# A change to a kernel

A Trainium2 kernel in raw Bass. Each change is traced through the code before it is run; then its result is given, and at the end why.

## The inputs

From the reference program:

~~~python
kernel_name = 'mk_decoder_postln_d2_seqx_r4_792e1f'
~~~

The reference program's inputs, by name, type and shape:

~~~text
x: float32 [8, 256, 256]
ctx_768: float32 [8, 256, 192]
L0_attn_W_qkv: float32 [256, 768]
L0_attn_b_qkv: float32 [768]
L0_attn_W_vconv: float32 [256, 3]
L0_xattn_Wv: float32 [128, 256]
L0_xattn_bv: float32 [128]
L0_xattn_Wt: float32 [128, 192]
L0_xattn_bt: float32 [128]
L0_ffn_w1_w: float32 [1024, 256]
L0_ffn_w1_s: float32 [1024]
L0_ffn_w2_w: float32 [1024, 256]
L0_ffn_w2_s: float32 [1024]
L0_ffn_h1_w: float32 [1024, 1024]
L0_ffn_h1_s: float32 [1024]
L0_ffn_h2_w: float32 [1024, 1024]
L0_ffn_h2_s: float32 [1024]
L0_ffn_w3_w: float32 [256, 1024]
L0_ffn_w3_s: float32 [256]
L1_attn_Wqkv: float32 [768, 256]
L1_attn_bqkv: float32 [768]
L1_attn_Wout: float32 [256, 256]
L1_attn_bout: float32 [256]
L1_attn_proj: float32 [16, 16, 64]
L1_xattn_Wq: float32 [256, 256]
L1_xattn_bq: float32 [256]
L1_xattn_Wk: float32 [192, 256]
L1_xattn_bk: float32 [256]
L1_xattn_Wv: float32 [192, 256]
L1_xattn_bv: float32 [256]
L1_xattn_Wo: float32 [256, 256]
L1_xattn_bo: float32 [256]
L1_ffn_gate_w: float32 [256, 8]
L1_ffn_w1: float32 [8, 256, 1024]
L1_ffn_b1: float32 [8, 1024]
L1_ffn_w2: float32 [8, 1024, 256]
L1_ffn_b2: float32 [8, 256]
~~~

## The kernel

This version passes the check below. Parts that the changes do not touch are left out, as marked.

~~~python
from contextlib import ExitStack
import numpy as np
import concourse.bass as bass
from concourse import mybir
F32 = mybir.dt.float32
F32R = mybir.dt.float32r
U32 = mybir.dt.uint32
ALU = mybir.AluOpType
ACT = mybir.ActivationFunctionType
AX = mybir.AxisListType
P = 128
B, S, D = 8, 256, 256
DC = 192
TT = S // P
NT = B * TT
KC = D // P
CK = DC // 2
HID = 1024
FC = HID // P
NH, DH, M = 16, 16, 64
NE = 8
SB = 512
NSB = B * S // SB
BPS = SB // S
EPS_LN = 1e-5
DELTA = 1e-6
CLAMP = 10000.0
MASKED = -3.0e38
VW = 34
# ... lines 30 to 35 stand in the diff
    def do(self, instruction, after=(), signal=None):
        if signal is None:
            self.count += 1
            signal = (self.sem, 1, self.count)
        self.queue.append((list(after), instruction, signal))
        return (signal[0], signal[2])
    def quiet(self, instruction, after=()):
        self.queue.append((list(after), instruction, None))
    def last(self):
        return (self.sem, self.count)
    def play(self, eng):
        seen = {}
        for after, instruction, signal in self.queue:
            for sem, value in after:
                if value > seen.get(id(sem), 0):
                    eng.wait_ge(sem, value)
                    seen[id(sem)] = value
            made = instruction(eng)
            if signal is not None:
                made.then_inc(signal[0], signal[1])
class Turns:
    def __init__(self, buffers, after=()):
        self.free = [(b, list(after)) for b in buffers]
    def take(self):
        return self.free.pop(0)
    def give(self, buffer, readers):
# ... lines 62 to 67 stand in the diff
        def sem(name):
            return ctx.enter_context(nc.semaphore(name))
        def sb(name, shape, dt=F32, scope=ctx, side="left"):
            return scope.enter_context(nc.sbuf_tensor(name, shape, dt, side=side))
        pe, act, dve, pool = (Engine(sem(f"s_{n}")) for n in ("pe", "act", "dve", "pool"))
        sp = Engine(None)
        out_sem = sem("s_out")
        banks = Turns([ctx.enter_context(nc.psum_tensor(f"bank{i}", [P, 512], F32)) for i in range(8)])
        loads = {}
        def load(name, dst, src, after=()):
            if name not in loads:
                loads[name] = [sem(f"l_{name}"), 0]
            loads[name][1] += 16
            return sp.do(lambda e: e.dma_start(dst, src), after, (loads[name][0], 16, loads[name][1]))
        def matmuls(terms, after=()):
            n = len(terms)
            for i, (o, st, mv) in enumerate(terms):
                def mm(e, o=o, st=st, mv=mv, i=i):
                    return e.matmul(o, st, mv, start=(i == 0), stop=(i == n - 1))
                if i < n - 1:
                    pe.quiet(mm, after if i == 0 else ())
                else:
                    tok = pe.do(mm, after if i == 0 else ())
            return tok
        def product(o, pairs, after=()):
            terms = []
            for (sh, sl), (mh, ml) in pairs:
                terms += [(o, sl, mh), (o, sh, ml), (o, sh, mh)]
            return matmuls(terms, after)
        def transposes(bank, parts, after=()):
            for i, (dst, src) in enumerate(parts):
                n = src.shape[0]
                fn = lambda e, dst=dst, src=src, n=n: e.transpose(dst, src, ident[0:n, 0:n])
                if i < len(parts) - 1:
                    pe.quiet(fn, after if i == 0 else ())
                else:
                    tok = pe.do(fn, after if i == 0 else ())
            return tok
        def act_do(o, i, func, after=(), **kw):
            return act.do(lambda e: e.activation(o, i, func, **kw), after)
        def tt(eng, o, x, y, op, after=()):
            return eng.do(lambda e: e.tensor_tensor(o, x, y, op), after)
        def ts(eng, o, x, s1, s2, op0, op1=None, after=()):
            if op1 is None:
                return eng.do(lambda e: e.tensor_scalar(o, x, s1, s2, op0), after)
            return eng.do(lambda e: e.tensor_scalar(o, x, s1, s2, op0, op1), after)
        def stt(o, x, s, y, op0, op1, after=(), **kw):
            return dve.do(lambda e: e.scalar_tensor_tensor(out=o, in0=x, scalar=s, in1=y, op0=op0, op1=op1, **kw),
                          after)
        def copy(eng, o, i, after=()):
            return eng.do(lambda e: e.tensor_copy(o, i), after)
        def f(ap):
            return ap.bitcast(F32)
        def split_bank(hi, lo, bank_ap, after):
            t_hi = act_do(hi, bank_ap, ACT.Identity, after)
            t_lo = tt(dve, lo, bank_ap, f(hi), ALU.subtract, [*after, t_hi])
            return [t_hi, t_lo]
        def split_biased(parts, after):
            for hi, lo, ps, bias in parts:
                t_hi = act_do(hi, ps, ACT.Identity, after, bias=bias)
            for hi, lo, ps, bias in parts:
                t_lo = stt(lo, ps, bias, f(hi), ALU.add, ALU.subtract, [*after, t_hi])
            return [t_hi, t_lo]
        def split_dve(hi, lo, x, after):
            t_hi = copy(dve, hi, x, after)
            t_lo = tt(dve, lo, x, f(hi), ALU.subtract, [t_hi])
            return [t_hi, t_lo]
        def split_pool(hi, lo, x, after):
            t_hi = ts(pool, hi, x, 1.0, 0.0, ALU.mult, ALU.add, after=after)
            t_lo = tt(pool, lo, x, f(hi), ALU.subtract, [t_hi])
            return [t_hi, t_lo]
# ... lines 139 to 160 stand in the diff
            c0 = b * S + t * P
            return [(xt_hi[:, c, c0:c0 + P], xt_lo[:, c, c0:c0 + P]) for c in range(KC)]
        x_ready = [None] * B
        xt_ready = [None] * B
        ln_turn = [0]
        def layernorm(b, r, r_ready, xt_readers, last=False):
            i = ln_turn[0] % 2
            ln_turn[0] += 1
            for t in range(TT):
                t_st = dve.do(lambda e, t=t: e.bn_stats(ln_stats[:, i, t, :], r[:, t, :]), r_ready if t == 0 else ())
            for t in range(TT):
                t_mv = dve.do(lambda e, t=t: e.bn_aggr(ln_mv[:, i, t, :], ln_stats[:, i, t, :]), [t_st])
            t_ve = ts(dve, ln_rstd[:, i, :], ln_mv[:, i, :, 1], EPS_LN, None, ALU.add, after=[t_mv])
            t_rs = tt(pool, ln_rstd[:, i, :], ln_rstd[:, i, :], minus_half[:, 0:TT], ALU.pow, [t_ve, t_const])
            yield
            for t in range(TT):
                t_x = ts(dve, x_tok[:, b * TT + t, :], r[:, t, :], ln_mv[:, i, t, 0:1], ln_rstd[:, i, t:t + 1],
                         ALU.subtract, ALU.mult, after=[t_rs])
            x_ready[b] = [t_x]
            if last:
                return
            r_bufs.give(r, [t_x])
            yield
            bank, free = banks.take()
            t_tr = transposes(bank, [(bank[:, c * S + t * P:c * S + (t + 1) * P],
                                      x_tok[:, b * TT + t, c * P:(c + 1) * P])
                                     for c in range(KC) for t in range(TT)], [t_x, t_const, *free])
            hi = xt_hi[:, :, b * S:(b + 1) * S]
            lo = xt_lo[:, :, b * S:(b + 1) * S]
# ... lines 190 to 196 stand in the diff
            raw_view = raw[0:source.shape[0], 0:n].rearrange("p (a b) -> p a b", a=source.shape[1])
            t_l = load(f"staging{i}", raw_view, source, free)
            toks = split(hi, lo, raw_view, [t_l, *after])
            staging_t.give((i, raw), toks)
            return toks
        plan = []
        def at(round_, gen):
            plan.append((round_, len(plan), gen))
        t_ident = load("ident", ident[:, :], a["ident"])
# ... lines 206 to 211 stand in the diff
        wconv = sb("wconv", [P, KC, 3], F32, early)
        t_bc = [load("a_bias", bqkv[:, :], a["A_b"]), load("a_conv", wconv[:, :, :], a["A_wconv"])]
        def load_x(b):
            buf, free = xraw.take()
            t_l = load(f"xT{b % 2}", buf[:, :, :], a["xT"][:, :, b * S:(b + 1) * S], free)
            t_x = load(f"x{b % 2}", x_tok[:, b * TT:(b + 1) * TT, :], a["x"][:, b * TT:(b + 1) * TT, :])
            x_ready[b] = [t_x]
            hi = xt_hi[:, :, b * S:(b + 1) * S]
            lo = xt_lo[:, :, b * S:(b + 1) * S]
            xt_ready[b] = (split_dve if b < 2 else split_pool)(hi, lo, buf[:, :, :], [t_l])
            xraw.give(buf, xt_ready[b])
            return
            yield
        at(0, load_x(0))
        t_wq = []
        def split_wqkv():
            t_wq.extend(weights(split_dve, wqkv[0][:, :, :], wqkv[1][:, :, :], a["A_wqkv"]))
            return
# ... lines 230 to 233 left out
        qa = [[sb(f"qa_{n}{i}", [P, KC, S], F32R, early) for n in ("hi", "lo")] for i in range(2)]
        ka = [[sb(f"ka_{n}{i}", [P, KC, S], F32R, early) for n in ("hi", "lo")] for i in range(2)]
# ... lines 236 to 239 left out
        ctok_t = Turns([[sb(f"ctok_{n}{i}", [P, TT, D], F32R, early) for n in ("hi", "lo")] for i in range(2)])
        sm_t = Turns([sb(f"scoreA{i}", [P, 3 * P], F32, early) for i in range(2)])
        pa_t = Turns([sb(f"probA{i}", [P, 3 * P], F32, early) for i in range(2)])
        pta_t = Turns([[sb(f"probTA_{n}{i}", [P, 3 * P], F32R, early) for n in ("hi", "lo")] for i in range(2)])
# ... lines 244 to 247 left out
        def attention_a(b):
# ... lines 249 to 252 left out
            need = [*xt_ready[b], *t_wq, *t_bc]
            done = []
            for which in range(3):
                bank, free = banks.take()
                for c in range(KC):
                    col = (which * KC + c) * P
                    t_mm = product(bank[:, c * S:(c + 1) * S],
# ... lines 260 to 274 left out
            t_c = []
            for c in range(KC):
                w = [wconv[:, c, j:j + 1] for j in range(3)]
                t_u = ts(pool, uT[:, c, :], vp[:, c, 2:S + 2], w[2], 1.0, ALU.mult, ALU.mult, after=[*t_v, *uc_free])
                t_1 = stt(cT[:, c, :], vp[:, c, 0:S], w[0], uT[:, c, :], ALU.mult, ALU.add, [t_u])
# ... lines 280 to 283 left out
            t_s = product(bank[:, 0:P], [((qh[:, k, 0:P], ql[:, k, 0:P]), (kh[:, k, 0:P], kl[:, k, 0:P]))
                                         for k in range(KC)], [*done[0], *done[1], *free])
            t_s = product(bank[:, P:3 * P], [((qh[:, k, P:S], ql[:, k, P:S]), (kh[:, k, :], kl[:, k, :]))
# ... lines 287 to 353 left out
        wv_b = [sb(f"bwv_{n}", [P, KC, P], F32R, early) for n in ("hi", "lo")]
        wt_b = [sb(f"bwt_{n}", [CK, 2, P], F32R, early) for n in ("hi", "lo")]
        b_bias = sb("b_bias", [P, 2], F32, early)
        t_ones = pool.do(lambda e: e.memset(ones[:, :], 1.0))
# ... lines 358 to 372 left out
        vt_t = Turns([[sb(f"vt_{n}{i}", [P, 2, S], F32R, early) for n in ("hi", "lo")] for i in range(4)])
# ... lines 374 to 438 left out
        def run():
            todo = sorted(plan)
            plan.clear()
            live, r = [], 0
            while todo or live:
                while todo and todo[0][0] <= r:
                    live.append(todo.pop(0)[2])
                live = [g for g in live if next(g, "end") != "end"]
                r += 1
# ... lines 448 to 579 left out
        for v, _ in vpad2_t.free:
# ... lines 581 to 798 left out
        t_d = fence()
        epart = ExitStack()
        sbe = lambda name, shape, dt=F32: sb(name, shape, dt, epart, "right")
# ... lines 802 to 825 left out
        def prelude_e(b):
# ... lines 827 to 831 left out
            for half in range(2):
# ... lines 833 to 848 left out
                toks = [t_m, t_q]
# ... lines 850 to 854 left out
            for half in range(2):
                bank, free = banks.take()
                for j in range(2):
                    n = 2 * half + j
                    t_mm = product(bank[:, j * S:(j + 1) * S],
                                   [((ek[0][:, k, n * P:(n + 1) * P], ek[1][:, k, n * P:(n + 1) * P]),
                                     (cxh[:, k, :], cxl[:, k, :])) for k in range(2)], [*t_cx, *free])
                toks = split_biased([(kh[:, n, :], kl[:, n, :], bank[:, (n % 2) * S:(n % 2 + 1) * S],
# ... lines 863 to 868 left out
            for t in range(TT):
                t_mm = product(bank[:, t * D:(t + 1) * D],
# ... lines 871 to 882 left out
        def head_e(b, h):
            st = state_e[b]
            rows, n = slice(32 * (h % 4), 32 * (h % 4) + 32), h // 4
            qs, (kh, kl) = st["q"], st["k"]
            bank, free = banks.take()
            for t in range(TT):
                o = bank[:, t * S:(t + 1) * S]
                q = qs[rows, n, t * P:(t + 1) * P]
                t_s = matmuls([(o, q, kl[rows, n, :]), (o, q, kh[rows, n, :])], [*st["qk_ready"], *free])
# ... lines 892 to 895 left out
            small, sm_free = sme_t.take()
# ... lines 897 to 899 left out
            t_c = ts(dve, sc[:, :, :], bank[:, :].rearrange("p (t s) -> p t s", t=TT), lim, -lim, ALU.min, ALU.max,
# ... lines 901 to 906 left out
            for t in range(TT):
                t_p = act_do(pr[:, t, :], sc[:, t, :], ACT.Exp, [t_nm, *p_free], scale=scale_e, bias=nmx[:, t:t + 1])
            se_t.give(sc, [t_p])
            sme_t.give(small, [t_p])
            yield
            bank, free = banks.take()
            t_t = transposes(bank, [(bank[:, kt * S + t * P:kt * S + (t + 1) * P], pr[:, t, kt * P:(kt + 1) * P])
                                    for kt in range(TT) for t in range(TT)], [t_p, *free])
            pe_t.give(pr, [t_t])
            (ph, pl), pt_free = pte_t.take()
            both = bank[:, :].rearrange("p (k s) -> p k s", k=TT)
            t_hi = act_do(ph[:, :, :], both, ACT.Identity, [t_t, *pt_free])
            yield
            ready = [t_hi, tt(dve, pl[:, :, :], both, f(ph[:, :, :]), ALU.subtract, [t_hi])]
            banks.give(bank, ready)
            yield
            if h == 0:
                st["accs"] = [banks.take() for _ in range(3)]
            weighted_values(st, h, [(kt, ph[:, kt, :], pl[:, kt, :], slice(0, S)) for kt in range(TT)], ready)
# ... lines 926 to 939 stand in the diff
            yield
# ... lines 941 to 952 stand in the diff
            for t in range(TT):
                t_e = act_do(ex[:, t, :], lg[:, t, :], ACT.Exp, [t_m], bias=small[:, t, 0:1],
                             accum_out=small[:, t, 1:2])
            yield
            t_r = dve.do(lambda e: e.reciprocal(small[:, :, 2], small[:, :, 1]), [t_e])
            for t in range(TT):
                t_g = ts(dve, ex[:, t, :], ex[:, t, :], small[:, t, 2:3], None, ALU.mult, after=[t_r])
            for t in range(TT):
                t_t = dve.do(lambda e, t=t: e.max(top[:, t, :], ex[:, t, :]), [t_g])
# ... lines 962 to 983 stand in the diff
            yield
# ... lines 985 to 995 stand in the diff
            st = state_e[b]
            yield from finish_heads(b, [x for x, _ in st["accs"]], pe.last(), 0.0, eo, t_eo,
                                    st["xb"], st["t_xb"], [st["xt_last"]], route)
        for b in range(B):
            at(max(0, 4 + NH * b - 5), prelude_e(b))
            for h in range(NH):
                at(4 + NH * b + h, head_e(b, h))
            at(4 + NH * b + 4, place(state_e, b, []))
            at(4 + NH * b + NH + 4, finish_e(b))
# ... lines 1005 to 1107 stand in the diff
        def _(e):
            pe.play(e)
        @block.scalar
        def _(e):
            act.play(e)
        @block.vector
        def _(e):
            dve.play(e)
        @block.gpsimd
        def _(e):
            pool.play(e)
        @block.sync
# ... lines 1120 to 1125 stand in the diff
    from concourse.bass_utils import run_bass_kernel_spmd as _run
    g = {k: np.asarray(v) for k, v in inputs.items()}
    def rows(w, n=P):
        return w.reshape(w.shape[0] // n, n, *w.shape[1:]).swapaxes(0, 1)
    def cols(v):
        return v.reshape(-1, P).T
    def wide(v):
        return np.broadcast_to(v, (P, v.shape[0]))
    def slots(w):
        w = w.reshape(*w.shape[:-1], NH, 1, DH)
        return np.broadcast_to(w, (*w.shape[:-2], 2, DH)).reshape(*w.shape[:-3], NH * 2 * DH)
    tri = np.tril(np.ones((P, P), np.float32))
    L0, L1 = "L0_", "L1_"
    w12 = np.stack([g[L0 + "ffn_w1_w"].T.reshape(KC, P, 4, 2, P), g[L0 + "ffn_w2_w"].T.reshape(KC, P, 4, 2, P)])
    w12 = w12.transpose(3, 2, 0, 4, 1, 5).reshape(4, P, CW)
    square = [g[L0 + f"ffn_{n}_w"].T.reshape(FC, P, FC, P).transpose(2, 1, 0, 3).reshape(FC, P, CW) for n in ("h1", "h2")]
    w3 = g[L0 + "ffn_w3_w"].T.reshape(2, 4, P, D).transpose(0, 2, 1, 3).reshape(2, P, CW)
    proj = np.zeros((P, NH // 2, 2, M), np.float32)
# ... lines 1144 to 1146 left out
    laid = {
# ... lines 1148 to 1158 left out
        "A_wconv": rows(g[L0 + "attn_W_vconv"]),
        "B_wv": rows(g[L0 + "xattn_Wv"].T),
        "B_wt": rows(g[L0 + "xattn_Wt"].T, CK),
        "B_b": np.stack([g[L0 + "xattn_bv"], g[L0 + "xattn_bt"]], 1),
        "C_w": np.concatenate([w12, *square, w3]),
        "C_s": np.stack([cols(g[L0 + f"ffn_{n}_s"]) for n in ("w1", "w2", "h1", "h2")], 1),
        "C_s3": wide(g[L0 + "ffn_w3_s"]),
        "D_w": rows(g[L1 + "attn_Wqkv"].T),
        "D_b": cols(g[L1 + "attn_bqkv"][:2 * D]),
        "D_bv": wide(g[L1 + "attn_bqkv"][2 * D:]),
        "D_wo": rows(g[L1 + "attn_Wout"].T),
        "D_bo": wide(g[L1 + "attn_bout"]),
        "D_proj": proj.reshape(P, NH // 2, P),
        "E_wq": rows(slots(g[L1 + "xattn_Wq"])),
        "E_wk": rows(slots(g[L1 + "xattn_Wk"]), CK),
        "E_b": np.concatenate([cols(slots(g[L1 + "xattn_bq"])), cols(slots(g[L1 + "xattn_bk"]))], 1),
        "E_wv": rows(g[L1 + "xattn_Wv"], CK),
        "E_bv": wide(g[L1 + "xattn_bv"]),
# ... lines 1177 to 1190 stand in the diff
    return r.results[0]["out_x"].reshape(B, S, D)
~~~

## The check

Each version is built for the chip and then run in the instruction-level simulator with its race detector on. The run must end, and the outputs must be finite and agree with the reference within bounds. A version can fail by a data race, a semaphore race, a deadlock, NaN or inf, wrong values, a read of memory that it has not written, or a refusal by the build. The simulator fills memory that was never written with NaN and refuses most reads of bytes that still belong to an earlier tile.

## Change 1, to the kernel above

~~~diff
--- before.py
+++ after.py
@@ -30,6 +30,11 @@
 VH = 3
 NVT = -(-NH // VH)
 CW = 1024
+TOPK = 2
+BT = 256
+XPB = B * S // BT
+NBK = (TOPK * B * S - NE) // BT + NE
+NONE = 1 << 20
 class Engine:
     def __init__(self, sem):
         self.sem, self.count, self.queue = sem, 0, []
@@ -62,6 +67,7 @@
         self.free.append((buffer, list(readers)))
 def build(nc, a, out):
     ctx = ExitStack()
+    mid = ExitStack()
     early = ExitStack()
     late = ExitStack()
     with ctx:
@@ -139,22 +145,37 @@
         def fence():
             return [x.last() for x in (pe, act, dve, pool)]
         x_tok = sb("x_tok", [P, NT, D])
-        xt_hi = sb("xt_hi", [P, KC, B * S], F32R)
-        xt_lo = sb("xt_lo", [P, KC, B * S], F32R)
         ident = sb("ident", [P, P])
+        ones = sb("ones", [P, P])
         ln_stats = sb("ln_stats", [P, 2, TT, 6])
         ln_mv = sb("ln_mv", [P, 2, TT, 2])
         ln_rstd = sb("ln_rstd", [P, 2, TT])
         minus_half = sb("minus_half", [P, 4])
-        r_bufs = Turns([sb(f"resid{i}", [P, TT, D]) for i in range(3)])
-        mask_a = sb("mask_a", [P, 3 * P])
-        ones = sb("ones", [P, P])
-        ctx_raw = Turns([(i, sb(f"ctx_raw{i}", [CK, 2, S])) for i in range(2)])
-        ctx_t = Turns([[sb(f"ctx_{n}{i}", [CK, 2, S], F32R) for n in ("hi", "lo")] for i in range(2)])
         gw_raw = sb("gw_raw", [P, KC, NE])
-        gates = sb("gates", [P, NT, NE])
         b2_sb = sb("b2", [NE, D])
         iota8 = sb("iota8", [P, NE])
+        shares = sb("shares", [P, NT, TOPK])
+        before = sb("before", [P, P])
+        seen = sb("seen", [P, NE])
+        codes = sb("codes", [P, NT, TOPK], U32)
+        block_no = sb("block_no", [P, NBK])
+        row_no = sb("row_no", [P, 1])
+        none_t = sb("none", [P, (NE * B * S + BT) // P], U32)
+        xt_hi = sb("xt_hi", [P, KC, B * S], F32R, mid)
+        xt_lo = sb("xt_lo", [P, KC, B * S], F32R, mid)
+        r_bufs = Turns([sb(f"resid{i}", [P, TT, D], F32, mid) for i in range(3)])
+        mask_a = sb("mask_a", [P, 3 * P], F32, mid)
+        ctx_raw = Turns([(i, sb(f"ctx_raw{i}", [CK, 2, S], F32, mid)) for i in range(2)])
+        ctx_t = Turns([[sb(f"ctx_{n}{i}", [CK, 2, S], F32R, mid) for n in ("hi", "lo")] for i in range(2)])
+        x_rows = nc.dram_tensor("x_rows", (B * S, D), F32, kind="Internal").ap()
+        y_rows = nc.dram_tensor("y_rows", (TOPK * B * S, D), F32, kind="Internal").ap()
+        slot_codes = nc.dram_tensor("slot_codes", (NE * B * S + BT, 1), U32, kind="Internal").ap()
+        dram_sems = {}
+        def signal_for(name):
+            if name not in dram_sems:
+                dram_sems[name] = [sem(f"w_{name}"), 0]
+            dram_sems[name][1] += 16
+            return (dram_sems[name][0], 16, dram_sems[name][1])
         def xt(buf, b, c):
             return buf[:, c, b * S:(b + 1) * S]
         def xt_tile(b, t):
@@ -190,7 +211,7 @@
             done = split_bank(hi, lo, bank[:, :].rearrange("p (c t) -> p c t", c=KC), [t_tr, *xt_readers])
             xt_ready[b] = done
             banks.give(bank, done)
-        staging_t = Turns([(i, sb(f"staging{i}", [P, KC * 3 * D])) for i in range(2)])
+        staging_t = Turns([(i, sb(f"staging{i}", [P, KC * 3 * D], F32, mid)) for i in range(2)])
         def weights(split, hi, lo, source, after=()):
             (i, raw), free = staging_t.take()
             n = int(np.prod(source.shape[1:]))
@@ -206,6 +227,13 @@
         t_mask_a = load("mask_a", mask_a[:, :], a["mask_a"])
         t_const = pool.do(lambda e: e.memset(minus_half[:, :], -0.5))
         t_const_ident = t_ident
+        t_rt = [load("gw", gw_raw[:, :, :], a["gate_w"]), load("b2", b2_sb[:, :], a["F_b2"]),
+                load("iota8", iota8[:, :], a["iota8"]), load("before", before[:, :], a["before"]),
+                load("codes", codes[:, :, :], a["codes"]), load("block_no", block_no[:, :], a["block_no"]),
+                load("row_no", row_no[:, :], a["row_no"]), pool.do(lambda e: e.memset(seen[:, :], 0.0))]
+        t_none = pool.do(lambda e: e.memset(none_t[:, :], NONE))
+        t_empty = sp.do(lambda e: e.dma_start(slot_codes.rearrange("(p n) one -> p (n one)", p=P), none_t[:, :]),
+                        [t_none], signal_for("empty"))
         xraw = Turns([sb(f"xraw{i}", [P, KC, S], F32, early) for i in range(2)])
         wqkv = [sb(f"wqkv_{n}", [P, KC, 3 * D], F32R, early) for n in ("hi", "lo")]
         bqkv = sb("bqkv", [P, 6], F32, early)
@@ -926,14 +954,18 @@
             pte_t.give((ph, pl), [pe.last()])
             if h == NH - 1:
                 vpad2_t.give(st["v"], [pe.last()])
-        t_gw = [load("gw", gw_raw[:, :, :], a["gate_w"], t_d), load("b2", b2_sb[:, :], a["F_b2"], t_d),
-                load("iota8", iota8[:, :], a["iota8"], t_d)]
         xtf_t = Turns([sbe(f"xtf{i}", [P, KC, S]) for i in range(1)], t_d)
-        rt_t = Turns([sbe(f"route{i}", [P, TT, 8, NE]) for i in range(2)], t_d)
+        rt_t = Turns([sbe(f"route{i}", [P, TT, 13, NE]) for i in range(2)], t_d)
         gT_t = Turns([sbe("gatesT", [NE, S])], t_d)
-        ridx_t = Turns([sbe(f"ridx{i}", [P, TT, NE], U32) for i in range(2)], t_d)
-        gates_ready = [None] * B
+        ridx_t = Turns([(sbe(f"ridx{i}", [P, TT, NE], U32), sbe(f"slot{i}", [P, TT, TOPK], U32)) for i in range(2)],
+                       t_d)
+        t_seen = [t_rt[-1]]
+        t_codes, t_rows = [], []
         def route(b):
+            t_store = sp.do(lambda e: e.dma_start(
+                x_rows[b * S:(b + 1) * S, :].rearrange("(t p) d -> p t d", p=P), x_tok[:, b * TT:(b + 1) * TT, :]),
+                x_ready[b], signal_for("x_rows"))
+            t_rows.append(t_store)
             xtf, x_free = xtf_t.take()
             t_x = tt(pool, xtf[:, :, :], f(xt_hi[:, :, b * S:(b + 1) * S]), f(xt_lo[:, :, b * S:(b + 1) * S]), ALU.add,
                      [*xt_ready[b], *x_free])
@@ -941,12 +973,14 @@
             bank, free = banks.take()
             for t in range(TT):
                 t_l = matmuls([(bank[:, t * NE:(t + 1) * NE], xtf[:, k, t * P:(t + 1) * P], gw_raw[:, k, :])
-                               for k in range(KC)], [t_x, *t_gw, *free])
+                               for k in range(KC)], [t_x, *t_rt, *free])
             xtf_t.give(xtf, [t_l])
             rt, rt_free = rt_t.take()
-            ridx, ri_free = ridx_t.take()
-            lg, ex, top, oh = rt[:, :, 0, :], rt[:, :, 1, :], rt[:, :, 2, :], rt[:, :, 3:5, :]
-            small, idf = rt[:, :, 5, :], rt[:, :, 6, :]
+            (ridx, slot), ri_free = ridx_t.take()
+            lg, ex, top = rt[:, :, 0, :], rt[:, :, 1, :], rt[:, :, 2, :]
+            oh, ohr = rt[:, :, 3:5, :], rt[:, :, 9:11, :]
+            small, idf, both, share = rt[:, :, 5, :], rt[:, :, 6, :], rt[:, :, 7, :], rt[:, :, 8, :]
+            rank = rt[:, :, 11, :]
             t_c = copy(dve, lg, bank[:, 0:TT * NE].rearrange("p (t e) -> p t e", t=TT), [t_l, *rt_free, *ri_free])
             banks.give(bank, [t_c])
             t_m = dve.do(lambda e: e.tensor_reduce(small[:, :, 0], lg, AX.X, ALU.max, negate=True), [t_c])
@@ -962,22 +996,47 @@
             for t in range(TT):
                 t_i = dve.do(lambda e, t=t: e.max_index(ridx[:, t, :], top[:, t, :], ex[:, t, :]), [t_t])
             t_f = copy(dve, idf, ridx[:, :, :], [t_i])
+            for t in range(TT):
+                for j in range(TOPK):
+                    t_o = ts(dve, oh[:, t, j, :], iota8[:, :], idf[:, t, j:j + 1], None, ALU.is_equal,
+                             after=[t_f, *t_rt])
+            t_b = tt(dve, both, oh[:, :, 0, :], oh[:, :, 1, :], ALU.add, [t_o])
             t_s = tt(dve, small[:, :, 3], top[:, :, 0], top[:, :, 1], ALU.add, [t_t])
             t_s = dve.do(lambda e: e.reciprocal(small[:, :, 3], small[:, :, 3]), [t_s])
-            for j in range(2):
-                t_s = tt(dve, small[:, :, 4 + j], top[:, :, j], small[:, :, 3], ALU.mult, [t_s])
-            for t in range(TT):
-                for j in range(2):
-                    t_o = ts(dve, oh[:, t, j, :], iota8[:, :], idf[:, t, j:j + 1], small[:, t, 4 + j:5 + j],
-                             ALU.is_equal, ALU.mult, after=[t_f, t_s, *t_gw])
-            t_g = tt(dve, gates[:, b * TT:(b + 1) * TT, :], oh[:, :, 0, :], oh[:, :, 1, :], ALU.add, [t_o])
-            rt_t.give(rt, [t_g])
-            ridx_t.give(ridx, [t_g])
-            gates_ready[b] = [t_g]
-            yield
-            bank, free = banks.take()
-            t_t = transposes(bank, [(bank[0:NE, t * P:(t + 1) * P], gates[:, b * TT + t, :]) for t in range(TT)],
+            for t in range(TT):
+                t_s2 = ts(dve, shares[:, b * TT + t, :], top[:, t, 0:TOPK], small[:, t, 3:4], None, ALU.mult, after=[t_s])
+            for t in range(TT):
+                n = b * TT + t
+                t_g = ts(dve, share[:, t, :], oh[:, t, 0, :], shares[:, n, 0:1], None, ALU.mult, after=[t_s2, t_o])
+                t_g = stt(share[:, t, :], oh[:, t, 1, :], shares[:, n, 1:2], share[:, t, :], ALU.mult, ALU.add, [t_g])
+            yield
+            bank, free = banks.take()
+            for t in range(TT):
+                terms = [(bank[:, t * NE:(t + 1) * NE], before[:, :], both[:, t, :]),
+                         (bank[:, t * NE:(t + 1) * NE], ones[:, :], seen[:, :])]
+                terms += [(bank[:, t * NE:(t + 1) * NE], ones[:, :], both[:, u, :]) for u in range(t)]
+                t_k = matmuls(terms, [t_b, *t_seen, t_ones, *free])
+            t_sn = [t_k]
+            for t in range(TT):
+                t_sn = [tt(dve, seen[:, :], seen[:, :], both[:, t, :], ALU.add, [t_b, *t_sn, *t_seen])]
+            t_seen[:] = t_sn
+            for j in range(TOPK):
+                t_p = tt(dve, ohr[:, :, j, :], oh[:, :, j, :], bank[:, 0:TT * NE].rearrange("p (t e) -> p t e", t=TT),
+                         ALU.mult, [t_k])
+            banks.give(bank, [t_p])
+            t_p = dve.do(lambda e: e.tensor_reduce(rank[:, :, 0:TOPK], ohr, AX.X, ALU.add), [t_p])
+            t_p = stt(slot[:, :, :], idf[:, :, 0:TOPK], float(B * S), rank[:, :, 0:TOPK], ALU.mult, ALU.add, [t_p, t_f])
+            for t in range(TT):
+                for j in range(TOPK):
+                    t_sc = pool.do(lambda e, t=t, j=j: e.indirect_dma_start(
+                        slot_codes, bass.IndirectOffsetOnAxis(ap=slot[:, t, j:j + 1], axis=0),
+                        codes[:, b * TT + t, j:j + 1], None), [t_p, t_empty, *t_rt], signal_for("codes"))
+            ridx_t.give((ridx, slot), [t_sc])
+            t_codes[:] = [t_sc]
+            bank, free = banks.take()
+            t_t = transposes(bank, [(bank[0:NE, t * P:(t + 1) * P], share[:, t, :]) for t in range(TT)],
                              [t_g, *free])
+            rt_t.give(rt, [t_t, t_p])
             gT, gT_free = gT_t.take()
             t_c = copy(dve, gT[:, :], bank[0:NE, 0:S], [t_t, *gT_free])
             banks.give(bank, [t_c])
@@ -985,11 +1044,11 @@
             bank, free = banks.take()
             for t in range(TT):
                 t_b = matmuls([(bank[:, t * D:(t + 1) * D], gT[:, t * P:(t + 1) * P], b2_sb[:, :])],
-                              [t_c, *t_gw, *free])
+                              [t_c, *t_rt, *free])
             gT_t.give(gT, [t_b])
             xs = x_tok[:, b * TT:(b + 1) * TT, :]
             t_a = tt(dve, xs, bank[:, :].rearrange("p (t d) -> p t d", t=TT), xs, ALU.add,
-                     [t_b, *x_ready[b], *xt_ready[b]])
+                     [t_b, t_store, *x_ready[b], *xt_ready[b]])
             banks.give(bank, [t_a])
             x_ready[b] = [t_a]
         def finish_e(b):
@@ -1005,103 +1064,209 @@
         run()
         epart.close()
         part.close()
+        mid.close()
         t_e = fence()
         fpart = ExitStack()
         sbf = lambda name, shape, dt=F32: sb(name, shape, dt, fpart, "right")
-        w1r_t = Turns([(i, sbf(f"w1raw{i}", [P, KC, HID])) for i in range(1)], t_e)
-        w2r_t = Turns([(i, sbf(f"w2raw{i}", [P, FC, D])) for i in range(1)], t_e)
+        BR = BT // P
+        PAIR = 2
+        W1C = KC * HID + FC
+        w1r_t = Turns([(i, sbf(f"w1raw{i}", [P, W1C])) for i in range(3)], t_e)
+        w2r_t = Turns([(i, sbf(f"w2raw{i}", [P, FC * D])) for i in range(3)], t_e)
         w1_t = Turns([[sbf(f"w1_{n}{i}", [P, KC, HID], F32R) for n in ("hi", "lo")] for i in range(2)], t_e)
         w2_t = Turns([[sbf(f"w2_{n}{i}", [P, FC, D], F32R) for n in ("hi", "lo")] for i in range(2)], t_e)
-        b1_sb = sbf("b1", [P, NE, FC])
-        t_b1 = load("b1", b1_sb[:, :, :], a["F_b1"], t_e)
-        gf_t = Turns([sbf(f"gf{i}", [P, SB]) for i in range(2)], t_e)
-        gh_t = Turns([[sbf(f"gh_{n}{i}", [P, SB], F32R) for n in ("hi", "lo")] for i in range(4)], t_e)
-        acc_ready = [x_ready[n // TT][0] for n in range(NT)]
-        experts = {}
-        def expert(e_):
-            (i, raw), free = w1r_t.take()
-            t_l = load(f"w1r{i}", raw[:, :, :], a["F_w1"][e_], free)
-            (h1, l1), w_free = w1_t.take()
-            (j, raw2), free2 = w2r_t.take()
-            t_l2 = load(f"w2r{j}", raw2[:, :, :], a["F_w2"][e_], free2)
-            (h2, l2), w2_free = w2_t.take()
-            split = split_dve if e_ == 0 else split_pool
-            t1, t2 = [], []
-            for q in range(4):
-                cols = slice(q * HID // 4, (q + 1) * HID // 4)
-                t1.append(split(h1[:, :, cols], l1[:, :, cols], raw[:, :, cols], [t_l, *w_free]))
-                ks = slice(q * FC // 4, (q + 1) * FC // 4)
-                t2.append(split(h2[:, ks, :], l2[:, ks, :], raw2[:, ks, :], [t_l2, *w2_free]))
-            w1r_t.give((i, raw), t1[-1])
-            w2r_t.give((j, raw2), t2[-1])
-            experts[e_] = ((h1, l1), t1, (h2, l2), t2)
-        ybanks = {}
-        expert(0)
-        def moe_chunk(e_, s, fc):
-            if s == 1 and fc == 0 and e_ + 1 < NE:
-                expert(e_ + 1)
-            (h1, l1), t1, (h2, l2), t2 = experts[e_]
-            cols = slice(s * SB, (s + 1) * SB)
-            need = [t for b in range(s * BPS, (s + 1) * BPS) for t in xt_ready[b]]
-            fcols = slice(fc * P, (fc + 1) * P)
-            bank, free = banks.take()
-            t_mm = product(bank[:, :], [((h1[:, k, fcols], l1[:, k, fcols]), (xt_hi[:, k, cols], xt_lo[:, k, cols]))
-                                        for k in range(KC)], [*need, *t1[fc // 2], *free])
+        xg_t = Turns([(i, sbf(f"xg{i}", [P, BR, D])) for i in range(3)], t_e)
+        xg_split_t = Turns([[sbf(f"xgT_{n}{i}", [P, KC, BT], F32R) for n in ("hi", "lo")] for i in range(2)], t_e)
+        gf_t = Turns([sbf(f"gf{i}", [P, PAIR * BT]) for i in range(2)], t_e)
+        gh_t = Turns([[sbf(f"gh_{n}{i}", [P, PAIR, BT], F32R) for n in ("hi", "lo")] for i in range(3)], t_e)
+        ysb_t = Turns([(i, sbf(f"yblock{i}", [P, BR, D])) for i in range(3)], t_e)
+        counts = sbf("counts", [P, NE])
+        ends = sbf("ends", [P, NE])
+        past = sbf("past", [P, NE])
+        expert_of = sbf("expert_of", [P, NBK])
+        row_stats = sbf("row_stats", [P, 4])
+        row_i = sbf("row_i", [P, 1], U32)
+        wrow_i = sbf("wrow_i", [P, NBK], U32)
+        block_codes = sbf("block_codes", [NBK, BT], U32)
+        block_codes_f = sbf("block_codes_f", [NBK, BT])
+        code_f = sbf("code_f", [P, BR * NBK])
+        token_f = sbf("token_f", [P, BR * NBK])
+        slot_i = sbf("slot_i", [P, BR * NBK], U32)
+        token_i = sbf("token_i", [P, BR * NBK], U32)
+        def gather(name, dst, rows, index, after):
+            if name not in loads:
+                loads[name] = [sem(f"l_{name}"), 0]
+            loads[name][1] += 16
+            return pool.do(lambda e: e.indirect_dma_start(
+                dst, None, rows, bass.IndirectOffsetOnAxis(ap=index, axis=0)), after, (loads[name][0], 16, loads[name][1]))
+        bank, free = banks.take()
+        t_n = matmuls([(bank[:, 0:NE], ones[:, :], seen[:, :])], [*t_seen, t_ones, *free])
+        t_n = copy(dve, counts[:, :], bank[:, 0:NE], [t_n, *t_e])
+        banks.give(bank, [t_n])
+        t_n = ts(dve, ends[:, :], counts[:, :], 0.0, None, ALU.is_gt, after=[t_n])
+        for i in range(1, XPB):
+            t_n = stt(ends[:, :], counts[:, :], float(i * BT), ends[:, :], ALU.is_gt, ALU.add, [t_n])
+        for i in range(1, NE):
+            t_n = tt(dve, ends[:, i:i + 1], ends[:, i:i + 1], ends[:, i - 1:i], ALU.add, [t_n])
+        t_p = ts(dve, past[:, :], ends[:, :], row_no[:, 0:1], None, ALU.is_le, after=[t_n])
+        t_p = dve.do(lambda e: e.tensor_reduce(row_stats[:, 0:1], past[:, :], AX.X, ALU.add), [t_p])
+        t_p = tt(dve, past[:, :], past[:, :], ends[:, :], ALU.mult, [t_p])
+        t_p = dve.do(lambda e: e.tensor_reduce(row_stats[:, 1:2], past[:, :], AX.X, ALU.max), [t_p])
+        t_p = stt(row_stats[:, 2:3], row_stats[:, 0:1], float(XPB), row_no[:, :], ALU.mult, ALU.add, [t_p])
+        t_p = tt(dve, row_stats[:, 2:3], row_stats[:, 2:3], row_stats[:, 1:2], ALU.subtract, [t_p])
+        t_p = ts(dve, row_i[:, :], row_stats[:, 2:3], float(NE * XPB), None, ALU.min, after=[t_p])
+        t_bc = gather("block_codes", block_codes[:, :], slot_codes.rearrange("(r s) one -> r (s one)", s=BT),
+                      row_i[0:NBK, 0:1], [t_p, *t_codes])
+        t_w = ts(dve, expert_of[:, :], block_no[:, :], ends[:, 0:1], None, ALU.is_ge, after=[t_n])
+        for i in range(1, NE - 1):
+            t_w = stt(expert_of[:, :], block_no[:, :], ends[:, i:i + 1], expert_of[:, :], ALU.is_ge, ALU.add, [t_w])
+        t_w = ts(dve, wrow_i[:, :], expert_of[:, :], float(P), row_no[:, 0:1], ALU.mult, ALU.add, after=[t_w])
+        raws = {}
+        def gather_weights(j):
+            (i, raw1), free1 = w1r_t.take()
+            (i2, raw2), free2 = w2r_t.take()
+            t_1 = gather(f"w1raw{i}", raw1[:, :], a["F_w1"], wrow_i[:, j:j + 1], [t_w, *free1])
+            t_2 = gather(f"w2raw{i2}", raw2[:, :], a["F_w2"], wrow_i[:, j:j + 1], [t_w, *free2])
+            raws[j] = (i, raw1, t_1, i2, raw2, t_2)
+        gather_weights(0)
+        gather_weights(1)
+        t_c = copy(dve, block_codes_f[:, :], block_codes[:, :], [t_bc])
+        bank, free = banks.take()
+        t_t = transposes(bank, [(bank[:, t * NBK:(t + 1) * NBK], block_codes_f[:, t * P:(t + 1) * P])
+                                for t in range(BR)], [t_c, *free])
+        t_c = copy(dve, code_f[:, :], bank[:, 0:BR * NBK], [t_t])
+        banks.give(bank, [t_c])
+        t_slot = copy(dve, slot_i[:, :], code_f[:, :], [t_c])
+        t_f = ts(dve, token_f[:, :], code_f[:, :], float(B * S), float(-B * S), ALU.is_ge, ALU.mult, after=[t_c])
+        t_f = tt(dve, token_f[:, :], token_f[:, :], code_f[:, :], ALU.add, [t_f])
+        t_tok = ts(dve, token_i[:, :], token_f[:, :], float(B * S - 1), None, ALU.min, after=[t_f])
+        xgs, xgTs, split_ws, ybanks = {}, {}, {}, {}
+        t_y_rows = []
+        def gather_x(j):
+            (i, xg), free = xg_t.take()
+            for t in range(BR):
+                t_g = gather(f"xg{i}", xg[:, t, :], x_rows, token_i[:, t * NBK + j:t * NBK + j + 1],
+                             [t_tok, *t_rows, *free])
+            xgs[j] = (i, xg, t_g)
+        def block_x(j):
+            i, xg, t_g = xgs.pop(j)
+            bank, free = banks.take()
+            t_tr = transposes(bank, [(bank[:, c * BT + t * P:c * BT + (t + 1) * P], xg[:, t, c * P:(c + 1) * P])
+                                     for c in range(KC) for t in range(BR)], [t_g, *free])
+            xg_t.give((i, xg), [t_tr])
+            (xh, xl), x_free = xg_split_t.take()
+            toks = split_bank(xh[:, :, :], xl[:, :, :], bank[:, :].rearrange("p (c t) -> p c t", c=KC),
+                              [t_tr, *x_free])
+            banks.give(bank, toks)
+            xgTs[j] = ((xh, xl), toks)
+        def split_w(j, q):
+            i, raw1, t_1, i2, raw2, t_2 = raws[j]
+            if q == 0:
+                split_ws[j] = (w1_t.take(), w2_t.take(), [])
+            ((h1, l1), free1), ((h2, l2), free2), toks = split_ws[j]
+            cols = slice(q * PAIR * P, (q + 1) * PAIR * P)
+            w1 = raw1[:, 0:KC * HID].rearrange("p (k n) -> p k n", k=KC)[:, :, cols]
+            fcs = slice(q * PAIR, (q + 1) * PAIR)
+            w2 = raw2[:, :].rearrange("p (k n) -> p k n", k=FC)[:, fcs, :]
+            t_h1 = act_do(h1[:, :, cols], w1, ACT.Identity, [t_1, *free1])
+            t_h2 = act_do(h2[:, fcs, :], w2, ACT.Identity, [t_2, *free2])
+            t_l1 = tt(dve, l1[:, :, cols], w1, f(h1[:, :, cols]), ALU.subtract, [t_h1, t_1])
+            t_l2 = tt(pool, l2[:, fcs, :], w2, f(h2[:, fcs, :]), ALU.subtract, [t_h2, t_2])
+            toks.append(([t_h1, t_l1], [t_h2, t_l2]))
+        def block_pair(j, q):
+            if q == 0:
+                if j + 2 < NBK:
+                    gather_weights(j + 2)
+                    gather_x(j + 2)
+            if j + 1 < NBK:
+                split_w(j + 1, q)
+                if q == PAIR:
+                    block_x(j + 1)
+            ((h1, l1), _), ((h2, l2), _), w_ready = split_ws[j]
+            (xh, xl), x_ready_j = xgTs[j]
+            i, raw1, _, i2, raw2, _ = raws[j]
+            bank, free = banks.take()
+            for u in range(PAIR):
+                fcols = slice((q * PAIR + u) * P, (q * PAIR + u + 1) * P)
+                t_mm = product(bank[:, u * BT:(u + 1) * BT],
+                               [((h1[:, k, fcols], l1[:, k, fcols]), (xh[:, k, :], xl[:, k, :])) for k in range(KC)],
+                               [*x_ready_j, *w_ready[q][0], *free])
             gf, gf_free = gf_t.take()
-            t_g = act_do(gf[:, :], bank[:, :], ACT.Gelu, [t_mm, t_b1, *gf_free], bias=b1_sb[:, e_, fc:fc + 1])
+            for u in range(PAIR):
+                bias = raw1[:, KC * HID + q * PAIR + u:KC * HID + q * PAIR + u + 1]
+                t_g = act_do(gf[:, u * BT:(u + 1) * BT], bank[:, u * BT:(u + 1) * BT], ACT.Gelu, [t_mm, *gf_free],
+                             bias=bias)
             banks.give(bank, [t_g])
             (gh, gl), g_free = gh_t.take()
-            ready = split_dve(gh[:, :], gl[:, :], gf[:, :], [t_g, *g_free])
+            ready = split_dve(gh[:, :, :], gl[:, :, :], gf[:, :].rearrange("p (u s) -> p u s", u=PAIR), [t_g, *g_free])
             gf_t.give(gf, ready)
-            if s == NSB - 1 and fc == FC - 1:
+            last = q == FC // PAIR - 1
+            if last:
                 w1_t.give((h1, l1), [t_mm])
-            yield
-            yield
-            if fc == 0:
-                ybanks[(e_, s)] = [banks.take() for _ in range(2)]
-            ys = ybanks[(e_, s)]
-            for t in range(SB // P):
-                bank, free = ys[t // 2]
-                o = bank[:, (t % 2) * D:(t % 2 + 1) * D]
-                st = slice(t * P, (t + 1) * P)
-                for i, (hh, ww) in enumerate(((gl, h2), (gh, l2), (gh, h2))):
-                    mm = lambda e, o=o, st=st, hh=hh, ww=ww, i=i, t=t: e.matmul(
-                        o, hh[:, st], ww[:, fc, :], start=(fc == 0 and i == 0 and t % 2 == 0),
-                        stop=(fc == FC - 1 and i == 2), skip_group_check=True)
-                    after = [*ready, *t2[fc // 2], *free] if i == 0 else ()
-                    if i == 2 and t == SB // P - 1:
-                        t_y = pe.do(mm, after)
-                    else:
-                        pe.quiet(mm, after)
+                xg_split_t.give((xh, xl), [t_mm])
+                w1r_t.give((i, raw1), [t_g])
+                w2r_t.give((i2, raw2), w_ready[q][1])
+            yield
+            if q == 0:
+                ybanks[j] = banks.take()
+            ybank, free = ybanks[j]
+            for u in range(PAIR):
+                fc = q * PAIR + u
+                for t in range(BR):
+                    o = ybank[:, t * D:(t + 1) * D]
+                    st = slice(t * P, (t + 1) * P)
+                    for n, (hh, ww) in enumerate(((gl, h2), (gh, l2), (gh, h2))):
+                        mm = lambda e, o=o, st=st, hh=hh, ww=ww, n=n, t=t, u=u, fc=fc: e.matmul(
+                            o, hh[:, u, st], ww[:, fc, :], start=(fc == 0 and n == 0 and t == 0),
+                            stop=(fc == FC - 1 and n == 2), skip_group_check=True)
+                        after = [*ready, *w_ready[q][1], *free] if n == 0 else ()
+                        if n == 2 and t == BR - 1 and u == PAIR - 1:
+                            t_y = pe.do(mm, after)
+                        else:
+                            pe.quiet(mm, after)
             gh_t.give((gh, gl), [t_y])
-            if fc < FC - 1:
+            if not last:
                 return
-            if s == NSB - 1:
-                w2_t.give((h2, l2), [t_y])
-            for t in range(SB // P):
-                bank, _ = ys[t // 2]
-                n = s * (SB // P) + t
-                acc_ready[n] = stt(x_tok[:, n, :], bank[:, (t % 2) * D:(t % 2 + 1) * D], gates[:, n, e_:e_ + 1],
-                                   x_tok[:, n, :], ALU.mult, ALU.add, [t_y, acc_ready[n], *gates_ready[n // TT]])
-                if t % 2:
-                    banks.give(bank, [acc_ready[n]])
-            if e_ == NE - 1:
-                for b in range(s * BPS, (s + 1) * BPS):
-                    yield from last_norm(b)
-        def last_norm(b):
-            yield from layernorm(b, x_tok[:, b * TT:(b + 1) * TT, :], [acc_ready[b * TT + t] for t in range(TT)],
-                                 [], last=True)
-            for t in range(TT):
-                n = b * TT + t
-                stored[0] += 16
-                sp.do(lambda e, n=n: e.dma_start(out[n], x_tok[:, n, :]), x_ready[b], (out_sem, 16, stored[0]))
+            w2_t.give((h2, l2), [t_y])
+            (n, ysb), y_free = ysb_t.take()
+            t_s = act_do(ysb[:, :, :], ybank[:, :].rearrange("p (t d) -> p t d", t=BR), ACT.Identity, [t_y, *y_free])
+            banks.give(ybank, [t_s])
+            for t in range(BR):
+                t_o = pool.do(lambda e, t=t: e.indirect_dma_start(
+                    y_rows, bass.IndirectOffsetOnAxis(ap=slot_i[:, t * NBK + j:t * NBK + j + 1], axis=0),
+                    ysb[:, t, :], None, bounds_check=TOPK * B * S - 1, oob_is_err=False),
+                    [t_s, t_slot], signal_for(f"y_rows{n}"))
+            ysb_t.give((n, ysb), [t_o])
+            t_y_rows[:] = [*t_y_rows[-2:], t_o]
+        gather_x(0)
+        gather_x(1)
+        for q in range(FC // PAIR):
+            split_w(0, q)
+        block_x(0)
+        for j in range(NBK):
+            for q in range(FC // PAIR):
+                at((FC // PAIR) * j + q, block_pair(j, q))
+        run()
+        yc_t = Turns([(i, sbf(f"yc{i}", [P, TOPK, TT, D])) for i in range(2)], t_e)
+        def combine(b):
+            (i, yc), free = yc_t.take()
+            for k in range(TOPK):
+                t_l = load(f"yc{i}", yc[:, k, :, :],
+                           y_rows.rearrange("(k b t p) d -> k b p t d", k=TOPK, b=B, t=TT)[k, b], [*t_y_rows, *free])
+            for t in range(TT):
+                for k in range(TOPK):
+                    n = b * TT + t
+                    t_a = stt(x_tok[:, n, :], yc[:, k, t, :], shares[:, n, k:k + 1], x_tok[:, n, :], ALU.mult, ALU.add,
+                              [t_l, *x_ready[b]])
+                    x_ready[b] = [t_a]
+            yc_t.give((i, yc), [t_a])
+            yield from layernorm(b, x_tok[:, b * TT:(b + 1) * TT, :], [t_a], [], last=True)
+            stored[0] += 16
+            sp.do(lambda e: e.dma_start(out[b * TT:(b + 1) * TT].rearrange("t p d -> p t d"),
+                                        x_tok[:, b * TT:(b + 1) * TT, :]), x_ready[b], (out_sem, 16, stored[0]))
         stored = [0]
-        i = 0
-        for e_ in range(NE):
-            for s in range(NSB):
-                for fc in range(FC):
-                    at(i, moe_chunk(e_, s, fc))
-                    i += 1
+        for b in range(B):
+            at(b, combine(b))
         run()
         block = ctx.enter_context(nc.Block())
         @block.tensor
@@ -1120,6 +1285,8 @@
         def _(e):
             sp.play(e)
             e.wait_ge(out_sem, stored[0])
+            for s, value in dram_sems.values():
+                e.wait_ge(s, value)
         fpart.close()
 def kernel(**inputs):
     import concourse.bacc as _bacc
@@ -1177,14 +1344,19 @@
         "E_wo": rows(g[L1 + "xattn_Wo"]),
         "E_bo": wide(g[L1 + "xattn_bo"]),
         "gate_w": rows(g[L1 + "ffn_gate_w"]),
-        "F_w1": g[L1 + "ffn_w1"].reshape(NE, KC, P, HID).transpose(0, 2, 1, 3),
-        "F_w2": g[L1 + "ffn_w2"].reshape(NE, FC, P, D).transpose(0, 2, 1, 3),
-        "F_b1": g[L1 + "ffn_b1"].reshape(NE, FC, P).transpose(2, 0, 1),
+        "F_w1": np.concatenate([g[L1 + "ffn_w1"].reshape(NE, KC, P, HID).transpose(0, 2, 1, 3).reshape(NE * P, KC * HID),
+                                g[L1 + "ffn_b1"].reshape(NE, FC, P).transpose(0, 2, 1).reshape(NE * P, FC)], 1),
+        "F_w2": g[L1 + "ffn_w2"].reshape(NE, FC, P, D).transpose(0, 2, 1, 3).reshape(NE * P, FC * D),
+        "before": np.triu(np.ones((P, P), np.float32), 1),
+        "codes": np.arange(TOPK * B * S, dtype=np.uint32).reshape(TOPK, NT, P).transpose(2, 1, 0),
+        "block_no": np.broadcast_to(np.arange(NBK, dtype=np.float32), (P, NBK)),
+        "row_no": np.arange(P, dtype=np.float32)[:, None],
         "F_b2": g[L1 + "ffn_b2"],
     }
     nc = _bacc.Bacc("TRN2", target_bir_lowering=False, num_devices=1)
     arrays = {f"in_{k}": np.ascontiguousarray(v) for k, v in laid.items()}
-    aps = {k: nc.dram_tensor(f"in_{k}", arrays[f"in_{k}"].shape, F32, kind="ExternalInput").ap() for k in laid}
+    aps = {k: nc.dram_tensor(f"in_{k}", arrays[f"in_{k}"].shape, mybir.dt.from_np(arrays[f"in_{k}"].dtype),
+                             kind="ExternalInput").ap() for k in laid}
     out = nc.dram_tensor("out_x", (NT, P, D), F32, kind="ExternalOutput").ap()
     build(nc, aps, out)
     r = _run(nc, [arrays], core_ids=[0])
~~~

### Trace

1. Hunks in order.
- Constants: TOPK 2, BT 256, XPB 8, NBK = 4088 // 256 + 8 = 23, NONE 2^20.
- A new `mid` scope takes xt, resid, mask_a, ctx and staging. Persistent routing tiles are added, with DRAM `x_rows`, `y_rows`, `slot_codes` (16640 × 1) and `signal_for` semaphores.
- The loads `t_rt` move to the start; `slot_codes` is filled with NONE.
- `route` stores x, ranks tokens by matmul and scatters codes on semaphore `w_codes`.
- The expert phase becomes 23 gathered blocks, a scatter to `y_rows` and `combine`.
- SP gets final waits; host layouts and input dtypes change.

2. Space and scope order. `ctx` tiles precede `mid` tiles, which precede `early` tiles, in the printed lines. Right side per partition in the last phase:
- w1raw 3 × 2056 × 4 = 24672; w2raw 24576
- w1 32768; w2 32768
- xg 6144; xgT 8192; gf 4096; gh 12288; yblock 6144; yc 8192; small tiles about 3 KiB

That is about 163 KB, plus about 20 KB persistent, well under the 208 KiB usable. The earlier phases grow by under 2 KiB; their total cannot be formed because the lines are left out. `ones` is memset at `t_ones`, and both new readers list it.

3. The `x_rows` semaphore. `signal_for("x_rows")` gives 16, 32, … 128 on one semaphore, and `t_a` waits `t_store` = 16(b+1). Can two stores be in flight? Store b+1 waits `x_ready[b+1]`, a DVE token. `finish_e` calls are 16 rounds apart, and `route(b)` has about four yields, so `t_a` of b stands before the layernorm of b+1 on the in-order DVE queue. DVE has waited for 16(b+1) before store b+1 issues. Closed by `[t_b, t_store, …]`.

4. The `codes` semaphore. Each `route(b)` issues 4 scatters: values 16 to 64 for b=0, 80 to 128 for b=1, up to 512 for b=7. `ridx_t.give((ridx, slot), [t_sc])` attaches the last value. The FIFO holds two buffers, so route 2 takes buffer 0 with `ri_free` = [(codes, 64)], and its `t_c` on DVE waits ≥ 64.

5. What orders the scatters of route 1 after the completion of those of route 0? They wait `[t_p, t_empty, *t_rt]`. `t_p` is a DVE token of route 1, whose `ri_free` is `t_d` only. No engine waits on `w_codes` before route 2. So increments 80 to 128 are issued with no wait on 64 behind them. The Trainium skill, in "DMA: Bandwidth & Descriptors", states that when two DMAs in flight share a semaphore the later one's engine completions can fill the count of the earlier, and that the same queue does not order completion. The wait ≥ 64 in route 2 can therefore be met by, for example, three scatters of route 0 plus one of route 1, while the fourth still reads `slot`, which route 2 rewrites. The same holds for route 3 waiting on 128: route 2's scatters follow only the wait on 64. This is a wait that different increments can meet, present in the program on every schedule.

6. Rank arithmetic. `before` is strictly upper triangular, so lhsT.T counts earlier partitions; `ones` × `seen` adds earlier batches and `ones` × `both[:, u]` earlier tiles. The group for t=0 (columns 0:8) finishes before the `start` of t=1 (columns 8:16), so its data stands. `seen` is updated after `t_k`, and the next matmul waits `t_seen`. slot = expert × 2048 + rank < 16384. Indices are unique. Slices 3:5, 5, 6, 7, 8, 9:11 and 11 of `rt` are disjoint. `rt_t.give(rt, [t_t, t_p])` covers PE reads of `both` (`t_k` precedes `t_t`) and the DVE readers. `t_s2` reads `top` behind `t_s`, which waited `t_t`. The `stt` converts fp32 to U32 on exact integers. Nothing wrong in values here.

7. Block table. `ends` is the cumulative sum of ceil(count/256); row = expert × 8 + j − last end passed, clamped to 64, the all-NONE row (16640/256 = 65 rows). With 4096 assignments the block count is at most 23. `block_codes` waits `t_codes` = 512, the total of all 32 scatters, a safe value. `row_no` and `block_no` were awaited by DVE through `t_rt`. `expert_of` counts ends 0 to 6, so at most 7, and `wrow_i` ≤ 1023. NONE tokens clamp to 2047; NONE slots are dropped by `bounds_check`. 2^20 is exact in fp32.

8. Buffer counts. After `gather_weights(0)` and `(1)`, `block_pair(0,0)` takes the third raw buffer; buffer 0 is given at round 3 and taken at round 4. `w1_t` has two: block 0 in the prologue, block 1 at round 0, given at round 3, taken at round 4. `w2_t` of block 0 is given in the second half of pair (0,3), at round 4; `live` runs older generators first, so the give precedes the take in `split_w(2, 0)`. `xg_split` is given at round 3 and taken at round 6. No empty pop occurs.

9. Raw weight release. `w1r_t.give((i, raw1), [t_g])` names only the Gelu. Is the DVE read `t_l1` covered? `t_g` waits `t_mm`, which waits `w_ready[3][0]`, containing the last `t_l1`. `w2r` is released on `[t_h2, t_l2]` of q=3; earlier Pool reads are in order or awaited through PE. The gathers use one semaphore per buffer, each awaited in full before reuse.

10. `xg` and `y_rows` semaphores are per slot, two DMAs each, awaited at multiples of 32; the next pair waits on `free`, which implies the earlier total. `t_y_rows` keeps the last three tokens (blocks 20, 21, 22), one per semaphore. `combine` loads use `yc{i}` per slot. Every row of `y_rows` is written once, by its unique code. These close.

11. PSUM in the block. `ybank` has `start` only at fc 0, n 0, t 0; columns 256:512 find cleared bits and overwrite, then accumulate. ACT alone reads the bank after `t_y`. `split_bank` has DVE wait for `t_hi`. No two engines share a bank unordered.

12. Remaining places. The new `t_rt` loads each have their own semaphore. The scatter target is the whole of `slot_codes`; disjoint indices make the writes distinct, though nothing orders them, and the Trainium skill does not say how such accesses are counted by a race detector. The `yc` tiles are first written behind `t_e`. In `combine`, chained `stt` writes to tile n wait on `x_ready[b]`. The operand legality of the indirect DMAs on GpSimd is in line with the engine table; the bodies of `finish_heads` and `fence` callers are partly left out.

13. Weighing. The build has no visible cause for refusal. Arithmetic and buffer counts hold. The shared `w_codes` semaphore has an intermediate wait (64 in route 2) with unordered later increments from route 1; it arises in the attention phase, before the expert blocks, and on every schedule. A data race report on the concurrent scatters into `slot_codes` is possible but less certain. The forecast is a semaphore race.

Verdict before the run: it fails with a semaphore race (chance of passing: 27 in 100).

### Result

The version failed with a semaphore race.

~~~text
SemaphoreRace: DVE (I-18284) waits for semaphore $140 w_codes >= 64, which can be met by Pool (I-21125) (incremented it to 16), Pool (I-21128) (incremented it to 32), Pool (I-21131) (incremented it to 48), Pool (I-21134) (incremented it to 64) and also by Pool (I-21150) (incremented it to 80), Pool (I-21153) (incremented it to 96), Pool (I-21156) (incremented it to 112), Pool (I-21159) (incremented it to 128): on hardware the wait may pass after either.
~~~

## Why change 1 failed

Another version passed the same check. Against the failing version:

~~~diff
--- before.py
+++ after.py
@@ -964,7 +964,7 @@
         def route(b):
             t_store = sp.do(lambda e: e.dma_start(
                 x_rows[b * S:(b + 1) * S, :].rearrange("(t p) d -> p t d", p=P), x_tok[:, b * TT:(b + 1) * TT, :]),
-                x_ready[b], signal_for("x_rows"))
+                [*x_ready[b], *t_rows[-2:-1]], signal_for(f"x_rows{b % 2}"))
             t_rows.append(t_store)
             xtf, x_free = xtf_t.take()
             t_x = tt(pool, xtf[:, :, :], f(xt_hi[:, :, b * S:(b + 1) * S]), f(xt_lo[:, :, b * S:(b + 1) * S]), ALU.add,
@@ -1030,9 +1030,9 @@
                 for j in range(TOPK):
                     t_sc = pool.do(lambda e, t=t, j=j: e.indirect_dma_start(
                         slot_codes, bass.IndirectOffsetOnAxis(ap=slot[:, t, j:j + 1], axis=0),
-                        codes[:, b * TT + t, j:j + 1], None), [t_p, t_empty, *t_rt], signal_for("codes"))
+                        codes[:, b * TT + t, j:j + 1], None), [t_p, t_empty, *t_rt], signal_for(f"codes{b % 2}"))
             ridx_t.give((ridx, slot), [t_sc])
-            t_codes[:] = [t_sc]
+            t_codes.append(t_sc)
             bank, free = banks.take()
             t_t = transposes(bank, [(bank[0:NE, t * P:(t + 1) * P], share[:, t, :]) for t in range(TT)],
                              [t_g, *free])
~~~

All 32 scatters into `slot_codes` count on one semaphore, `signal_for("codes")`, four per route: 16 to 64 for route 0, 80 to 128 for route 1. `ridx_t` holds two buffers, so route 2 takes route 0's, and its `t_c` on DVE waits `w_codes >= 64` through `*ri_free`. Route 1's scatters wait only `[t_p, t_empty, *t_rt]`, and its `ri_free` is `t_d`, so nothing places them after the count of 64. The message shows this: I-18284 can be met by I-21125 to I-21134 or by I-21150 to I-21159.

The rule comes from the Trainium skill, "DMA: Bandwidth & Descriptors": one semaphore per in-flight slot, since a later DMA's completions can fill an earlier count. The message agrees.

The repair's `signal_for(f"codes{b % 2}")` gives each slot its own semaphore. Route 2 waits `codes0` ≥ 64, and its own scatters follow through `t_p`, so only route 0's four can supply the count. `t_codes.append(t_sc)` makes the `block_codes` gather wait both totals, 256 each. For the reported wait this is a cure. The diff also splits `x_rows` over two semaphores; the message names no wait there, so nothing shows that this part was needed.

A chip is exposed too: the wait can pass while a route 0 scatter is unfinished and route 2 goes on to rewrite `slot`; whether that scatter still needs `slot` by then is not shown by any run.

The trace in hindsight. Steps 4 and 5 decided it, with the right semaphore, the right wait (64, on DVE, in route 2) and the right competing increments (80 to 128). Step 2 recounts to 159840 bytes before the small tiles, and step 7 to 23 blocks and 65 rows. Step 3 rested partly on a guess: the four yields of `route` can be counted in the printed lines, but the order inside `finish_heads` is left out. Step 2 rightly left the earlier-phase total open, since it needs left-out lines. The possible second fault in steps 12 and 13, unordered scatters into `slot_codes`, stands unchanged in the passing version, so the checker does not object to it.

To carry over. When DMAs from a rotating buffer signal completion on one cumulative semaphore, check every intermediate wait value for later DMAs that are ordered neither after that wait nor after the increments it counts; such DMAs need one of these orders, a wait for the total that includes them, or a semaphore for each in-flight slot.
